# A change to a kernel

A Trainium2 kernel in Tile. Each change is traced through the code before it is run; then its result is given, and at the end why.

## The inputs

From the reference program:

~~~python
kernel_name = 'mk_gnn_ffn_d2_gnn_r8_2711c7'
~~~

The reference program's inputs, by name, type and shape:

~~~text
x: float32 [12500, 256]
src: int32 [212500]
dst: int32 [212500]
L0_gnn_W: float32 [256, 256]
L0_gnn_att_src: float32 [4, 64]
L0_gnn_att_dst: float32 [4, 64]
L0_gnn_bias: float32 [256]
L0_ffn_Wr: float32 [256, 8]
L0_ffn_br: float32 [8]
L0_ffn_W1: float32 [8, 256, 256]
L0_ffn_b1: float32 [8, 256]
L0_ffn_g1: float32 [8, 256]
L0_ffn_be1: float32 [8, 256]
L0_ffn_m1: float32 [8, 256]
L0_ffn_v1: float32 [8, 256]
L0_ffn_W2: float32 [8, 256, 256]
L0_ffn_b2: float32 [8, 256]
L0_ffn_g2: float32 [8, 256]
L0_ffn_be2: float32 [8, 256]
L0_ffn_m2: float32 [8, 256]
L0_ffn_v2: float32 [8, 256]
L0_ffn_Wo: float32 [8, 256, 256]
L0_ffn_bo: float32 [8, 256]
L1_gnn_W: float32 [256, 256]
L1_gnn_att_src: float32 [8, 32]
L1_gnn_att_dst: float32 [8, 32]
L1_gnn_bias: float32 [256]
L1_gnn_gamma: float32 [256]
L1_gnn_beta: float32 [256]
L1_ffn_W_gat: float32 [256, 16]
L1_ffn_att_src: float32 [4, 4]
L1_ffn_att_dst: float32 [4, 4]
L1_ffn_b_gat: float32 [16]
L1_ffn_ln_gamma: float32 [16]
L1_ffn_ln_beta: float32 [16]
L1_ffn_W1: float32 [4, 256, 512]
L1_ffn_b1: float32 [4, 512]
L1_ffn_W2: float32 [4, 512, 256]
L1_ffn_b2: float32 [4, 256]
L1_ffn_edge_index: int32 [2, 131072]
~~~

## The kernel

This version passes the check below. Parts that the changes do not touch are left out, as marked.

~~~python
from contextlib import ExitStack
import concourse.bass as bass
import concourse.tile as tile
from concourse import mybir
from concourse.bass import ds
F32 = mybir.dt.float32
BF16 = mybir.dt.bfloat16
I32 = mybir.dt.int32
AF = mybir.ActivationFunctionType
ALU = mybir.AluOpType
AX = mybir.AxisListType
PSUM = bass.MemoryType.PSUM
DRAM = bass.MemoryType.DRAM
N = 12500
D = 256
P = 128
NT = 125
NTILE = N // NT
NPAIR = NTILE // 2
E0 = 212500
R0, C0 = 125, 1700
EG = 131072
RG, CG = 128, 1024
T0 = 18
TG = 17
NTG = 66
NTH = 104
FP = 64
BP = 2560
NEG = -1.0e30
PADV = 255.0
SB0, SBG = 100, 128
def window(ap, dims):
    return bass.AP(ap.tensor, ap.offset, dims, runtime_checks=ap.runtime_checks)
class Graph:
    def __init__(self, H, W, T, E, blk, nblk):
        self.H, self.W, self.T, self.E = H, W, T, E
        self.C = W // H
        self.ROW = W + 2 * H
        self.blk, self.nblk = blk, nblk
        self.eps_den = None
def build(tc, d, out, stop=None, force_slow=False):
    nc = tc.nc
    ctx = ExitStack()
    with ctx:
        _build(ctx, tc, nc, d, out, stop, force_slow)
def _build(ctx, tc, nc, d, out, stop, force_slow):
    v, s, pe, gp, sy = nc.vector, nc.scalar, nc.tensor, nc.gpsimd, nc.sync
    s.preload_act_table_set("natural_log_exp_and_others")
    cp = ctx.enter_context(tc.tile_pool(name="const", bufs=1))
    dr = ctx.enter_context(tc.tile_pool(name="dram", bufs=1, space=DRAM))
    g0 = Graph(4, D, T0, E0, SB0, E0 // SB0)
    g1 = Graph(8, D, T0, E0, SB0, E0 // SB0)
    g2 = Graph(4, 16, TG, EG, SBG, EG // SBG)
    g0.tab = dr.tile([N, g0.ROW], F32, name="tab0")
    g1.tab = dr.tile([N, g1.ROW], F32, name="tab1")
    g2.tab = dr.tile([N, g2.ROW], F32, name="tab2")
    g0.srcp = g1.srcp = dr.tile([E0 + BP], I32, name="srcp0")
    g0.dlp = g1.dlp = dr.tile([FP + E0 + BP], BF16, name="dlp0")
    g2.srcp = dr.tile([EG + BP], I32, name="srcp2")
    g2.dlp = dr.tile([FP + EG + BP], BF16, name="dlp2")
    dst2 = dr.tile([EG + P], I32, name="dst2")
    dst0p = dr.tile([E0 + P], I32, name="dst0p")
    g0.dsti = g1.dsti = dst0p
    g2.dsti = dst2
    x2d = dr.tile([N, D], F32, name="x2d")
    x3d = dr.tile([N, D], F32, name="x3d")
    xt3d = dr.tile([NTILE + 1, P, 2 * NT], F32, name="xt3d")
    bmm = dr.tile([2, 4096], F32, name="bmm")
    ident = cp.tile([P, P], F32, name="ident")
    anti = cp.tile([P, P], F32, name="anti")
    iorow_i = cp.tile([P, P], I32, name="iorow_i")
    iocol_i = cp.tile([P, 1], I32, name="iocol_i")
    gp.iota(iorow_i, pattern=[[1, P]], base=0, channel_multiplier=0)
    gp.iota(iocol_i, pattern=[[1, 1]], base=0, channel_multiplier=1)
    iorow = cp.tile([P, P], F32, name="iorow")
    iocol = cp.tile([P, 2], F32, name="iocol")
# ... lines 78 to 81 left out
    rcol = cp.tile([P, 1], F32, name="rcol")
    v.tensor_scalar(rcol, iocol[:, 0:1], -1.0, float(P - 1), ALU.mult, ALU.add)
    v.tensor_scalar(anti, iorow, rcol, None, ALU.is_equal)
    iorb = cp.tile([P, 2, NT], BF16, name="iorb")
    v.tensor_copy(iorb[:, 0, :], iorow[:, :NT])
    v.tensor_scalar(iorb[:, 1, :], iorow[:, :NT], float(NT), None, ALU.add)
    ones = cp.tile([P, 1], F32, name="ones")
    v.memset(ones, 1.0)
    thr = cp.tile([P, 2], F32, name="thr")
    v.tensor_scalar(thr[:, 0:1], iocol[:, 0:1], float(NT), None, ALU.mult)
    v.tensor_scalar(thr[:, 1:2], iocol[:, 0:1], float(NT), float(NT), ALU.mult, ALU.add)
    zeros = cp.tile([P, T0], F32, name="zeros")
    v.memset(zeros, 0.0)
    eps5 = cp.tile([P, 1], F32, name="eps5")
    v.memset(eps5, 1e-5)
    def bcast(name, ap, n, rows=NT):
        t = cp.tile([rows, n], F32, name=name)
        sy.dma_start(t, ap.partition_broadcast(rows))
        return t
    def attw(g, name, w, asrc, adst):
        H, W = g.H, g.W
        wc = cp.tile([P, 2, g.ROW], F32, name=f"wc{name}")
        sy.dma_start(wc[:, :, 0:W], w.rearrange("(k p) c -> p k c", p=P))
        with tc.tile_pool(name=f"attw{name}", bufs=1) as tp:
            ab = tp.tile([P, 2, W], F32, name="ab")
            sy.dma_start(ab[:, 0, :], asrc.rearrange("h c -> (h c)").partition_broadcast(P))
            sy.dma_start(ab[:, 1, :], adst.rearrange("h c -> (h c)").partition_broadcast(P))
            for k in range(2):
                for q in range(2):
                    pr = tp.tile([P, W], F32, name=f"pr{k}{q}")
# ... lines 112 to 116 left out
    g0.wc = attw(g0, "0", d["L0_gnn_W"], d["L0_gnn_att_src"], d["L0_gnn_att_dst"])
    g1.wc = attw(g1, "1", d["L1_gnn_W"], d["L1_gnn_att_src"], d["L1_gnn_att_dst"])
    g2.wc = attw(g2, "2", d["L1_ffn_W_gat"], d["L1_ffn_att_src"], d["L1_ffn_att_dst"])
# ... lines 120 to 127 left out
    for g, nm in ((g0, "0"), (g1, "1"), (g2, "2")):
        g.prs = cp.tile([NT, NTILE, 3, 2 * g.H], BF16, name=f"prs{nm}")
    def pads(g, pp):
        pi = pp.tile([P, BP // P], I32, name="pi")
        pb = pp.tile([P, FP], BF16, name="pb")
        v.memset(pi, 0)
        v.memset(pb, PADV)
        sy.dma_start(g.srcp[ds(g.E, BP)].rearrange("(p f) -> p f", p=P), pi)
        sy.dma_start(g.dlp[ds(FP + g.E, BP)].rearrange("(p f) -> p f", p=P), pb[:, : BP // P])
        sy.dma_start(g.dlp[0:FP].rearrange("(o f) -> o f", o=1), pb[0:1, :])
        return pi
    def local_numbers(g, pp, df, rows, cols):
        q = pp.tile([rows, cols], F32, name="q")
        big = 1.5 * 2.0**23
        v.tensor_scalar(q, df, 1.0 / (2 * NT), -0.498, ALU.mult, ALU.add)
        v.tensor_scalar(q, q, big, None, ALU.add)
        v.tensor_scalar(q, q, big, None, ALU.subtract)
        dl = pp.tile([rows, cols], BF16, name="dl")
        v.scalar_tensor_tensor(dl, q, -2.0 * NT, df, ALU.mult, ALU.add)
        sy.dma_start(g.dlp[ds(FP, g.E)].rearrange("(p f) -> p f", f=cols), dl)
    def row_starts(g, pp, pps, df, rows, cols, nt, name):
        cmp = pp.tile([rows, NTH], F32, name="cmp")
        thrr = pp.tile([P, NTH], F32, name="thrr")
        v.tensor_scalar(thrr, iorow[:, :NTH], float(NT), None, ALU.mult)
        v.tensor_scalar(cmp, thrr[:rows], df[:, cols - 1 : cols], None, ALU.is_gt)
        pr = pps.tile([P, NTH], F32, name="ps")
        pe.matmul(pr[:NTH, 0:1], cmp, ones[:rows], start=True, stop=True)
        rf = pp.tile([NTH, 1], F32, name="rf")
        v.tensor_scalar(rf, pr[:NTH, 0:1], float(rows - 1), None, ALU.min)
        ri = pp.tile([NTH, 1], I32, name="ri")
        v.tensor_copy(ri, rf)
        rowi = pp.tile([NTH, cols], I32, name="rowi")
# ... lines 160 to 162 left out
        rowf = pp.tile([NTH, cols], F32, name="rowf")
        v.tensor_copy(rowf, rowi)
        cnt = pp.tile([NTH, 1], F32, name="cnt")
        v.tensor_scalar(rowf, rowf, thr[:NTH, 0:1], 0.0, ALU.is_lt, ALU.add, accum_out=cnt)
        rpc = pp.tile([NTH, 1], F32, name="rpc")
        v.scalar_tensor_tensor(rpc, rf, float(cols), cnt, ALU.mult, ALU.add)
        pr2 = pps.tile([P, NTH], F32, name="ps")
        pe.matmul(pr2[0:1, :], rpc, ident[:NTH, :NTH], start=True, stop=True)
        rpr = pp.tile([1, NTH], F32, name="rpr")
        v.tensor_copy(rpr, pr2[0:1, :])
        rpi = cp.tile([1, NTH], I32, name=f"rpi{name}")
        v.tensor_copy(rpi, rpr)
        win = 128.0 * g.T
        df1 = pp.tile([1, NTH], F32, name="df1")
        v.tensor_tensor(df1[:, :nt], rpr[:, 1 : nt + 1], rpr[:, 0:nt], ALU.subtract)
        ok = pp.tile([1, 4], F32, name="ok")
        mx = pp.tile([1, 2], F32, name="mx")
        v.tensor_reduce(mx[:, 0:1], df1[:, :nt], AX.X, ALU.max)
        v.tensor_scalar(ok[:, 0:1], mx[:, 0:1], win, None, ALU.is_le)
        df2 = pp.tile([1, NTH], F32, name="df2")
# ... lines 183 to 187 left out
    with tc.tile_pool(name="pre0", bufs=1) as pp, tc.tile_pool(name="pre0p", bufs=1, space=PSUM) as pps:
# ... lines 189 to 192 left out
        di = pp.tile([R0, C0], I32, name="di")
        sy.dma_start(di, d["dst"].rearrange("(p f) -> p f", f=C0))
        nx = pp.tile([R0, 1], I32, name="nx")
        v.memset(nx, N)
        sy.dma_start(nx[0 : R0 - 1], d["dst"].rearrange("(p f) -> p f", f=C0)[1:R0, 0:1])
        df = pp.tile([R0, C0 + 1], F32, name="df")
# ... lines 199 to 201 left out
        vio = pp.tile([R0, C0], F32, name="vio")
        viof = pp.tile([R0, 1], F32, name="viof")
        v.tensor_tensor(vio, df[:, 0:C0], df[:, 1 : C0 + 1], ALU.is_gt)
        v.tensor_reduce(viof, vio, AX.X, ALU.add)
        vps = pps.tile([1, 1], F32, name="vps")
        pe.matmul(vps, viof, ones[:R0], start=True, stop=True)
        rpi, ok = row_starts(g0, pp, pps, df[:, 0:C0], R0, C0, NTILE, "0")
        g0.rpi = g1.rpi = rpi
        v.tensor_scalar(ok[:, 3:4], vps, 0.0, None, ALU.is_equal)
        okm = pp.tile([1, 1], F32, name="okm")
        v.tensor_reduce(okm, ok, AX.X, ALU.min)
        flag0 = cp.tile([1, 1], I32, name="flag0")
# ... lines 214 to 216 left out
    with tc.tile_pool(name="sort", bufs=1) as pp, tc.tile_pool(name="sortp", bufs=2, space=PSUM) as pps:
        ei = d["L1_ffn_edge_index"]
        esrc = pp.tile([P, CG], I32, name="esrc")
        edst = pp.tile([P, CG], I32, name="edst")
        sy.dma_start(esrc, ei[0].rearrange("(p f) -> p f", f=CG))
        sy.dma_start(edst, ei[1].rearrange("(p f) -> p f", f=CG))
        ka = pp.tile([P, CG], F32, name="ka")
        kb = pp.tile([P, CG], F32, name="kb")
# ... lines 225 to 227 left out
        sgn = cp.tile([P, 8], F32, name="sgn")
        bit = pp.tile([P, 1], I32, name="bit")
# ... lines 230 to 232 left out
        sgx = cp.tile([P, 8], F32, name="sgx")
        v.tensor_tensor(sgx[:, 0:6], sgn[:, 0:6], sgn[:, 1:7], ALU.mult)
        v.tensor_scalar(sgx[:, 7:8], sgn[:, 0:1], -1.0, None, ALU.mult)
        cur = [ka, kb]
        def negate(view, sc=-1.0):
            v.tensor_scalar(view, view, sc, None, ALU.mult)
        def stage(j):
            a, b = cur
            av = a.rearrange("p (n two w) -> p n two w", two=2, w=1 << j)
            bv = b.rearrange("p (n two w) -> p n two w", two=2, w=1 << j)
            v.tensor_tensor(bv[:, :, 0, :], av[:, :, 0, :], av[:, :, 1, :], ALU.min)
            v.tensor_tensor(bv[:, :, 1, :], av[:, :, 0, :], av[:, :, 1, :], ALU.max)
            cur.reverse()
        def turn():
            a, b = cur
            for hlf in range(2):
                pt = pps.tile([P, 512], F32, name="pt")
                for q in range(4):
                    c = (hlf * 4 + q) * P
                    pe.transpose(pt[:, q * P : (q + 1) * P], a[:, c : c + P], ident)
                s.copy(b[:, hlf * 512 : (hlf + 1) * 512], pt)
            cur.reverse()
# ... lines 255 to 282 left out
        df = pp.tile([RG, CG], F32, name="df")
        v.tensor_copy(df, edst)
        local_numbers(g2, pp, df, RG, CG)
        rpi, ok = row_starts(g2, pp, pps, df, RG, CG, NTG, "2")
        g2.rpi = rpi
        v.tensor_copy(ok[:, 3:4], ok[:, 2:3])
        okm = pp.tile([1, 1], F32, name="okm")
        v.tensor_reduce(okm, ok, AX.X, ALU.min)
        flag2 = cp.tile([1, 1], I32, name="flag2")
        v.tensor_copy(flag2, okm)
        if force_slow:
            v.memset(flag2, 0)
    if stop == "pre":
        sy.dma_start(out[0:1, 0:104].bitcast(I32), g0.rpi)
        sy.dma_start(out[1:2, 0:104].bitcast(I32), g2.rpi)
        sy.dma_start(out[2:3, 0:1].bitcast(I32), flag0)
        sy.dma_start(out[3:4, 0:1].bitcast(I32), flag2)
        sy.dma_start(out[4 : 4 + 512].bitcast(I32).rearrange("a b -> (a b)"), dst2[0:EG])
        sy.dma_start(out[520 : 520 + 512].bitcast(I32).rearrange("a b -> (a b)"), g2.srcp[0:EG])
        return
    def rstd_of(sp, var, eps, name):
        n = var.shape[0]
        vp = sp.tile([n, 1], F32, name=f"vp{name}")
        v.tensor_scalar(vp, var, eps, None, ALU.add)
        y = sp.tile([n, 1], F32, name=f"ry{name}")
        s.activation(y, vp, AF.Ln)
        s.activation(y, y, AF.Exp, scale=-0.5)
        t = sp.tile([n, 1], F32, name=f"rt{name}")
        v.scalar_tensor_tensor(t, y, vp, y, ALU.mult, ALU.mult)
        v.tensor_scalar(t, t, -0.5, 1.5, ALU.mult, ALU.add)
        v.tensor_tensor(y, y, t, ALU.mult)
        return y
    def layernorm(sp, xt, name):
        n = xt.shape[0]
        st = sp.tile([n, 6], F32, name=f"bst{name}")
        v.bn_stats(st, xt)
        mv = sp.tile([n, 2], F32, name=f"bmv{name}")
        v.bn_aggr(mv, st)
        y = rstd_of(sp, mv[:, 1:2], 1e-5, name)
        xn = sp.tile([n, D], F32, name=f"xn{name}")
        v.tensor_scalar(xn, xt, mv[:, 0:1], y, ALU.subtract, ALU.mult)
        return xn
    def transposed(pm, xn, dst):
        pt = pm.tile([P, 2, NT], F32, name="mm")
        for k in range(2):
            pe.transpose(pt[:, k, :], xn[:, k * P : (k + 1) * P], ident[:NT, :NT])
        s.copy(dst, pt)
    def table(sp, pm, g, xT, i, static):
        pt = pm.tile([P, 512], F32, name="mm")
        for k in range(2):
            pe.matmul(pt[:NT, : g.ROW], xT[:, k, :], g.wc[:, k, :], start=(k == 0), stop=(k == 1))
        row = sp.tile([NT, g.ROW], F32, name="row")
        s.copy(row, pt[:NT, : g.ROW])
        sy.dma_start(g.tab[ds(i * NT, NT), :], row)
        if static:
            a = row[:, g.W : g.ROW]
            pr = g.prs[:, i]
            r1 = sp.tile([NT, 2 * g.H], F32, name="r1")
            v.tensor_copy(pr[:, 0, :], a)
            v.tensor_tensor(r1, a, pr[:, 0, :], ALU.subtract)
            v.tensor_copy(pr[:, 1, :], r1)
            v.tensor_tensor(pr[:, 2, :], r1, pr[:, 1, :], ALU.subtract)
    class FastPools:
        def __init__(self, c, g, rb=3):
            self.w = c.enter_context(tc.tile_pool(name="fw", bufs=2))
            self.r = c.enter_context(tc.tile_pool(name="fr", bufs=rb))
            self.po = c.enter_context(tc.tile_pool(name="fpo", bufs=1, space=PSUM))
            self.pc = c.enter_context(tc.tile_pool(name="fpc", bufs=1, space=PSUM))
            self.pu = c.enter_context(tc.tile_pool(name="fpu", bufs=2, space=PSUM))
            k = c.enter_context(tc.tile_pool(name="fk", bufs=1))
            H, T = g.H, g.T
            self.Q = [k.tile([P, 2, H, T], F32, name=f"Q{q}") for q in range(2)]
            self.z = [k.tile([P, 3 * H], F32, name=f"z{q}") for q in range(2)]
            self.fz = [k.tile([P, 3 * H], F32, name=f"fz{q}") for q in range(2)]
            self.S = [k.tile([2 * H, P + 1], F32, name=f"S{q}") for q in range(2)]
            for q in range(2):
                v.memset(self.Q[q], NEG)
                v.memset(self.z[q], 0.0)
                v.memset(self.fz[q], 0.0)
                v.memset(self.S[q], NEG)
    def agg_fast(fp, g, i):
        H, T, W, ROW, C = g.H, g.T, g.W, g.ROW, g.C
        par = i % 2
        idx = fp.w.tile([P, T + 1], I32, name="idx", bufs=4)
        v.tensor_copy(idx[0:1, T : T + 1], g.rpi[0:1, i : i + 1])
        st = sy.value_load(idx[0:1, T : T + 1], min_val=0, max_val=g.E)
        sy.dma_start(idx[:, 0:T], g.srcp[ds(st, P * T)].rearrange("(p t) -> p t", t=T))
        dlw = fp.w.tile([P, T + 2], BF16, name="dlw", bufs=3)
        sy.dma_start(dlw, window(g.dlp[ds(st + (FP - 1), P * T + 2)], [[T, P], [1, T + 2]]))
        drow = fp.w.tile([NT, P * T], BF16, name="drow")
        sy.dma_start(drow, g.dlp[ds(st + FP, P * T)].partition_broadcast(NT))
        R = fp.r.tile([P, T, ROW], F32, name="R")
        for t in range(T):
            gp.indirect_dma_start(
                out=R[:, t, :], out_offset=None, in_=g.tab[:, :],
                in_offset=bass.IndirectOffsetOnAxis(ap=idx[:, t : t + 1], axis=0))
        oht = drow.rearrange("p (e t) -> p e t", t=T)
        v.tensor_scalar(oht, oht, iocol[:NT, par : par + 1], None, ALU.is_equal)
        oh = fp.w.tile([P, T, NT], F32, name="oh")
        v.tensor_tensor(
            oh, dlw[:, 1 : T + 1].unsqueeze(2).to_broadcast([P, T, NT]),
            iorb[:, par, :].unsqueeze(1).to_broadcast([P, T, NT]), ALU.is_equal)
        ao = fp.po.tile([P, T, 2 * H], F32, name="ao")
# ... lines 386 to 388 left out
        aos = fp.w.tile([P, 2, H, T], F32, name="aos")
        s.copy(aos, ao.rearrange("p t (q h) -> p q h t", q=2))
        nb = fp.w.tile([P, T + 1], F32, name="nb")
        v.tensor_tensor(nb, dlw[:, 1 : T + 2], dlw[:, 0 : T + 1], ALU.not_equal)
        v.tensor_scalar(nb, nb, NEG, None, ALU.mult)
        Q, z, fz, S = (x[par] for x in (fp.Q, fp.z, fp.fz, fp.S))
        v.tensor_copy(Q[:, 0, :, 1:T], nb[:, 1:T].unsqueeze(1).to_broadcast([P, H, T - 1]))
        v.tensor_copy(Q[:, 1, :, 1:T], nb[:, T - 1 : 0 : -1].unsqueeze(1).to_broadcast([P, H, T - 1]))
        fm = fp.w.tile([P, 2, T], F32, name="fm")
        v.tensor_tensor_scan(fm[:, 0, :], nb[:, 0:T], zeros[:, :T], 0.0, ALU.add, ALU.min)
        v.tensor_tensor_scan(fm[:, 1, :], nb[:, T:0:-1], zeros[:, :T], 0.0, ALU.add, ALU.min)
        ib = fp.w.tile([P, 1], F32, name="ib")
        v.tensor_reduce(ib, nb[:, 1:T], AX.X, ALU.min)
        v.tensor_tensor(
            fz.rearrange("p (a h) -> p a h", h=H)[:, 0:3:2, :],
            nb[:, 0 : T + 1 : T].unsqueeze(2).to_broadcast([P, 2, H]),
            ib.unsqueeze(2).to_broadcast([P, 2, H]), ALU.add)
        pc = fp.pc.tile([P, 2, P], F32, name="pc")
        pe.matmul(pc[: 2 * H, 0, :], fz[:, 0 : 2 * H], ident, start=True, stop=False)
        pe.matmul(pc[: 2 * H, 0, :], fz[:, H : 3 * H], anti, start=False, stop=True)
        fs = fp.w.tile([2 * H, P], F32, name="fs")
        s.copy(fs, pc[: 2 * H, 0, :])
        asc = fp.w.tile([P, 2, H, T], F32, name="asc")
        s.copy(asc[:, 0], R[:, :, W : W + H].rearrange("p t h -> p h t"))
        s.copy(asc[:, 1], R[:, ::-1, W : W + H].rearrange("p t h -> p h t"))
        sc = fp.w.tile([P, 2, H, T], F32, name="sc")
        v.tensor_tensor_scan(
            sc.rearrange("p a h t -> p (a h t)"), Q.rearrange("p a h t -> p (a h t)"),
            asc.rearrange("p a h t -> p (a h t)"), NEG, ALU.add, ALU.max)
        v.tensor_copy(z.rearrange("p (a h) -> p a h", h=H)[:, 0:3:2, :], sc[:, :, :, T - 1])
        pe.matmul(pc[: 2 * H, 1, :], z[:, 0 : 2 * H], ident, start=True, stop=False)
        pe.matmul(pc[: 2 * H, 1, :], z[:, H : 3 * H], anti, start=False, stop=True)
        v.tensor_tensor_scan(S[:, 1 : P + 1], fs, pc[: 2 * H, 1, :], NEG, ALU.add, ALU.max)
        pc2 = fp.pc.tile([P, 2 * H], F32, name="pc2")
        pe.matmul(pc2[:, 0:H], S[:, 0:P], ident[: 2 * H, 0:H], start=True, stop=True)
        srv = fp.w.tile([2 * H, P], F32, name="srv")
        s.copy(srv, S[:, P - 1 :: -1])
        pe.matmul(pc2[:, H : 2 * H], srv, ident[: 2 * H, H : 2 * H], start=True, stop=True)
        c2 = fp.w.tile([P, 2, H, T], F32, name="c2")
        v.tensor_tensor(
            c2, fm.unsqueeze(2).to_broadcast([P, 2, H, T]),
            pc2.rearrange("p (a h) -> p a h", a=2).unsqueeze(3).to_broadcast([P, 2, H, T]), ALU.add)
        v.tensor_tensor(sc, sc, c2, ALU.max)
        seg = fp.w.tile([P, H, T], F32, name="seg")
        v.tensor_tensor(seg, sc[:, 0], sc[:, 1, :, ::-1], ALU.max)
        v.tensor_tensor(seg, seg, aos[:, 0], ALU.max)
        v.tensor_tensor(seg, seg, aos[:, 1], ALU.add)
        v.scalar_tensor_tensor(seg, seg, 0.2, seg, ALU.mult, ALU.max)
        e2 = c2
        v.tensor_tensor(e2[:, 0], asc[:, 0], aos[:, 1], ALU.add)
        v.tensor_tensor(e2[:, 1], aos[:, 0], aos[:, 1], ALU.add)
        v.scalar_tensor_tensor(e2, e2, 0.2, e2, ALU.mult, ALU.max)
        v.tensor_tensor(e2, e2, seg.unsqueeze(1).to_broadcast([P, 2, H, T]), ALU.subtract)
        s.activation(R[:, :, W:ROW].rearrange("p t a -> p a t"), e2.rearrange("p a h t -> p (a h) t"), AF.Exp)
        v.scalar_tensor_tensor(
            R[:, :, W + H : ROW], nb[:, 0:T].unsqueeze(2).to_broadcast([P, T, H]), 0.0,
            R[:, :, W + H : ROW], ALU.is_lt, ALU.mult)
        Rh = R[:, :, 0:W].rearrange("p t (h c) -> p t h c", h=H)
        v.tensor_tensor(Rh, Rh, R[:, :, W : W + H].unsqueeze(3).to_broadcast([P, T, H, C]), ALU.mult)
        U = fp.pu.tile([P, ROW], F32, name="U")
        for t in range(T):
            pe.matmul(U[:NT], oh[:, t, :], R[:, t, :], start=(t == 0), stop=(t == T - 1))
        return U[:NT]
    class SlowPools:
        def __init__(self, c):
            self.w = c.enter_context(tc.tile_pool(name="sw", bufs=1))
            self.p = c.enter_context(tc.tile_pool(name="sp", bufs=1, space=PSUM))
            k = c.enter_context(tc.tile_pool(name="sk", bufs=1))
            self.base = k.tile([P, 1], F32, name="base")
    def slow_ranges(g, c, name):
        k = c.enter_context(tc.tile_pool(name="srk", bufs=1))
        rng = k.tile([1, 2 * NTH], I32, name=f"rng{name}")
        nb, blk = g.nblk, g.blk
        rows = R0 if g is not g2 else RG
        per = nb // rows
        with tc.tile_pool(name="sr", bufs=1) as pp, tc.tile_pool(name="srp", bufs=1, space=PSUM) as pps:
            di = pp.tile([rows, per, blk], I32, name="di")
            sy.dma_start(di, g.dsti[0 : g.E].rearrange("(p a b) -> p a b", a=per, b=blk))
            df = pp.tile([rows, per, blk], F32, name="df")
            v.tensor_copy(df, di)
            for q, op in enumerate((ALU.max, ALU.min)):
                bm = pp.tile([rows, per], F32, name=f"bm{q}")
                v.tensor_reduce(bm, df, AX.X, op)
                sy.dma_start(bmm[q, 0:nb].rearrange("(p a) -> p a", a=per), bm)
            b1 = pp.tile([NTH, nb], F32, name="b1")
            b2 = pp.tile([NTH, nb], F32, name="b2")
            sy.dma_start(b1, bmm[0, 0:nb].partition_broadcast(NTH))
            sy.dma_start(b2, bmm[1, 0:nb].partition_broadcast(NTH))
            v.tensor_scalar(b1, b1, thr[:NTH, 0:1], None, ALU.is_ge)
            v.tensor_scalar(b2, b2, thr[:NTH, 1:2], None, ALU.is_lt)
            v.tensor_tensor(b1, b1, b2, ALU.mult)
            ii = pp.tile([NTH, nb], I32, name="ii")
            gp.iota(ii, pattern=[[1, nb]], base=0, channel_multiplier=0)
            io = pp.tile([NTH, nb], F32, name="io")
            v.tensor_copy(io, ii)
            lh = pp.tile([NTH, 2], F32, name="lh")
            v.scalar_tensor_tensor(b2, io, 1.0, b1, ALU.add, ALU.mult)
            v.tensor_reduce(lh[:, 1:2], b2, AX.X, ALU.max)
            v.tensor_scalar(io, io, -1.0, 8192.0, ALU.mult, ALU.add)
            v.tensor_tensor(b2, io, b1, ALU.mult)
            v.tensor_reduce(lh[:, 0:1], b2, AX.X, ALU.max)
            v.tensor_scalar(lh[:, 0:1], lh[:, 0:1], -1.0, 8192.0, ALU.mult, ALU.add)
            v.tensor_tensor(lh[:, 0:1], lh[:, 0:1], lh[:, 1:2], ALU.min)
            for q in range(2):
                pr = pps.tile([1, NTH], F32, name="pr")
                pe.matmul(pr, lh[:, q : q + 1], ident[:NTH, :NTH], start=True, stop=True)
                v.tensor_copy(rng[:, q * NTH : (q + 1) * NTH], pr)
        return rng
    def agg_slow(sl, g, i, rng, own):
        H, W, ROW, C, B = g.H, g.W, g.ROW, g.C, g.blk
# ... lines 499 to 501 left out
        nmx = w.tile([NT, H], F32, name="nmx")
        v.memset(nmx, NEG)
        acc = w.tile([NT, ROW], F32, name="acc")
        v.memset(acc, 0.0)
        def block(e):
            si = w.tile([B, 1], I32, name="si")
            sy.dma_start(si, g.srcp[ds(e * B, B)].rearrange("(p o) -> p o", o=1))
            di = w.tile([B, 1], I32, name="sdi")
            sy.dma_start(di, g.dsti[ds(e * B, B)].rearrange("(p o) -> p o", o=1))
            R = w.tile([B, ROW], F32, name="sR")
# ... lines 512 to 514 left out
            rel = w.tile([B, 1], F32, name="rel")
            v.tensor_copy(rel, di)
            v.tensor_tensor(rel, rel, sl.base[:B], ALU.subtract)
            oh = w.tile([B, NT], F32, name="soh")
            v.tensor_scalar(oh, iorow[:B, :NT], rel, None, ALU.is_equal)
            return R, oh
        with tc.For_i(lo, hi, 1) as e:
            R, oh = block(e)
            ohm = w.tile([B, NT], F32, name="ohm")
            v.tensor_scalar(ohm, oh, -NEG, NEG, ALU.mult, ALU.add)
            for h in range(H):
                X = w.tile([B, NT], F32, name="X")
                v.scalar_tensor_tensor(X, oh, R[:, W + h : W + h + 1], ohm, ALU.mult, ALU.add)
                px = sl.p.tile([NT, B], F32, name="px")
                pe.transpose(px, X, ident[:B, :B])
                mx = w.tile([NT, 1], F32, name="smx")
# ... lines 531 to 533 left out
        adm = w.tile([NT, 2 * H], F32, name="adm")
# ... lines 535 to 538 left out
        es = w.tile([NT, H], F32, name="es")
# ... lines 540 to 543 left out
        with tc.For_i(lo, hi, 1) as e:
            R, oh = block(e)
            pt = sl.p.tile([NT, B], F32, name="px")
            pe.transpose(pt, oh, ident[:B, :B])
            ohT = w.tile([NT, B], F32, name="ohT")
            v.tensor_copy(ohT, pt)
            pa = sl.p.tile([B, 2 * H], F32, name="pa")
            pe.matmul(pa, ohT, adm, start=True, stop=True)
            ee = w.tile([B, H], F32, name="ee")
# ... lines 553 to 559 left out
            pu = sl.p.tile([NT, W + H], F32, name="spu")
# ... lines 561 to 563 left out
    def load_own(sp, g, i):
        own = sp.tile([NT, g.ROW], F32, name="own")
        sy.dma_start(own, g.tab[ds(i * NT, NT), :])
        return own
    def normalised(sp, g, U, own):
        H, W, ROW, C = g.H, g.W, g.ROW, g.C
        dw = sp.tile([NT, 2 * H], F32, name="dw")
        s.copy(dw, U[:, W:ROW])
        ws = sp.tile([NT, H], F32, name="ws")
        v.scalar_tensor_tensor(ws, dw[:, 0:H], 0.0, dw[:, H : 2 * H], ALU.is_equal, ALU.add)
        tot = sp.tile([NT, H], F32, name="tot")
# ... lines 575 to 578 left out
        y = sp.tile([NT, W], F32, name=f"y{W}")
# ... lines 580 to 584 left out
    w0 = ctx.enter_context(tc.tile_pool(name="w0", bufs=1))
    E8 = 8
    W1 = w0.tile([P, E8, 2, D], F32, name="W1")
    W2 = w0.tile([P, E8, 2, D], F32, name="W2")
    Wo = w0.tile([P, E8, 2, D], F32, name="Wo")
    for t, n in ((W1, "L0_ffn_W1"), (W2, "L0_ffn_W2"), (Wo, "L0_ffn_Wo")):
        sy.dma_start(t, d[n].rearrange("e (k p) c -> p e k c", p=P))
    Wr = w0.tile([P, 2, E8], F32, name="Wr")
    sy.dma_start(Wr, d["L0_ffn_Wr"].rearrange("(k p) e -> p k e", p=P))
    bo = w0.tile([E8, D], F32, name="bo")
    sy.dma_start(bo, d["L0_ffn_bo"])
    bn = []
    with tc.tile_pool(name="bn", bufs=1) as tp, tc.tile_pool(name="bnp", bufs=1, space=PSUM) as tps:
        for l in "12":
            ld = {}
            for q in ("b", "g", "be", "m", "v"):
                t = tp.tile([16, P], F32, name=f"{q}{l}")
                sy.dma_start(t, d[f"L0_ffn_{q}{l}"].rearrange("e (j p) -> (e j) p", p=P))
                ld[q] = t
            sd = tp.tile([16, P], F32, name=f"sd{l}")
# ... lines 605 to 607 left out
            t = tp.tile([16, P], F32, name=f"t{l}")
# ... lines 609 to 616 left out
            pt = tps.tile([P, 2, 16], F32, name="pt")
            pe.transpose(pt[:, 0, :], sd, ident[:16, :16])
            pe.transpose(pt[:, 1, :], ld["b"], ident[:16, :16])
            sb = w0.tile([P, 2, 16], F32, name=f"bn{l}")
            v.tensor_copy(sb, pt)
            bn.append(sb)
    def softmax8(sp, lg):
        mx = sp.tile([NT, 1], F32, name="gmx")
        v.tensor_reduce(mx, lg, AX.X, ALU.max)
        v.tensor_scalar(mx, mx, -1.0, None, ALU.mult)
        ex = sp.tile([NT, E8], F32, name="gex")
        sm = sp.tile([NT, 1], F32, name="gsm")
        s.activation(ex, lg, AF.Exp, bias=mx, accum_out=sm)
        v.reciprocal(sm, sm)
        v.tensor_scalar(ex, ex, sm, None, ALU.mult)
        return ex
    def ffn0(sp, pm, xT, x1):
        gw = []
        for k in range(2):
            pg = pm.tile([P, 512], F32, name="mm")
            for c in range(2):
                pe.matmul(pg[:NT, :E8], xT[:, c, k * NT : (k + 1) * NT], Wr[:, c, :], start=(c == 0), stop=(c == 1))
            lg = sp.tile([NT, E8], F32, name="lg")
            v.tensor_tensor(lg, pg[:NT, :E8], brb, ALU.add)
            w = softmax8(sp, lg)
            gw.append(w)
            pw = pm.tile([P, 512], F32, name="mm")
            pe.transpose(pw[:E8, :NT], w, ident[:NT, :NT])
            wT = sp.tile([E8, NT], F32, name="wT")
            s.copy(wT, pw[:E8, :NT])
            pb = pm.tile([P, 512], F32, name="mm")
            pe.matmul(pb[:NT, :D], wT, bo, start=True, stop=True)
            v.tensor_tensor(x1[k], x1[k], pb[:NT, :D], ALU.add)
        for e in range(E8):
            h = xT
            for l, W in enumerate((W1, W2)):
                hn = sp.tile([P, 2, 2 * NT], F32, name=f"hid{l}", bufs=2)
                for j in range(2):
                    ph = pm.tile([P, 512], F32, name="mm")
                    for c in range(2):
                        pe.matmul(ph[:, : 2 * NT], W[:, e, c, j * P : (j + 1) * P], h[:, c, :], start=(c == 0), stop=(c == 1))
                    q = 2 * e + j
                    s.activation(hn[:, j, :], ph[:, : 2 * NT], AF.Relu, bias=bn[l][:, 1, q : q + 1], scale=bn[l][:, 0, q : q + 1])
                h = hn
            for k in range(2):
                po = pm.tile([P, 512], F32, name="mm")
                for c in range(2):
                    pe.matmul(po[:NT, :D], h[:, c, k * NT : (k + 1) * NT], Wo[:, e, c, :], start=(c == 0), stop=(c == 1))
                v.scalar_tensor_tensor(x1[k], po[:NT, :D], gw[k][:, e : e + 1], x1[k], ALU.mult, ALU.add)
    with tc.tile_pool(name="p0", bufs=3) as sp, tc.tile_pool(name="p0p", bufs=4, space=PSUM) as pm:
        for i in range(NTILE):
            xt = sp.tile([NT, D], F32, name="xt")
            sy.dma_start(xt, d["x"][ds(i * NT, NT), :])
            xn = layernorm(sp, xt, "a")
            xT = sp.tile([P, 2, NT], F32, name="xT")
            transposed(pm, xn, xT)
            table(sp, pm, g0, xT, i, True)
    def phase1_pair(sp, pm, pr, agg, static):
        xT = sp.tile([P, 2, 2 * NT], F32, name="xTp", bufs=2)
        x1 = []
        for k in range(2):
            i = pr * 2 + k
            xt = sp.tile([NT, D], F32, name="xt")
            sy.dma_start(xt, d["x"][ds(i * NT, NT), :])
            own = load_own(sp, g0, i)
            U = agg(i, own)
            y = normalised(sp, g0, U, own)
            v.tensor_tensor(xt, xt, bias0, ALU.add)
            xr = sp.tile([NT, D], F32, name="x1", bufs=4)
            v.tensor_tensor(xr, xt, y, ALU.add)
            xn = layernorm(sp, xr, "a")
            transposed(pm, xn, xT[:, :, k * NT : (k + 1) * NT])
            x1.append(xr)
        ffn0(sp, pm, xT, x1)
        for k in range(2):
            i = pr * 2 + k
            sy.dma_start(x2d[ds(i * NT, NT), :], x1[k])
            xn = layernorm(sp, x1[k], "a")
            xTk = sp.tile([P, 2, NT], F32, name="xTk")
            transposed(pm, xn, xTk)
            table(sp, pm, g1, xTk, i, static)
    def phase2_tile(sp, pm, i, agg, static):
        xt = sp.tile([NT, D], F32, name="xt")
        sy.dma_start(xt, x2d[ds(i * NT, NT), :])
        own = load_own(sp, g1, i)
        U = agg(i, own)
        y = normalised(sp, g1, U, own)
        v.tensor_tensor(y, y, bias1, ALU.add)
        yn = layernorm(sp, y, "a")
        v.tensor_tensor(yn, yn, gam1, ALU.mult)
        v.tensor_tensor(xt, xt, bet1, ALU.add)
        x3 = sp.tile([NT, D], F32, name="x3")
        v.tensor_tensor(x3, xt, yn, ALU.add)
        sy.dma_start(x3d[ds(i * NT, NT), :], x3)
        xn = layernorm(sp, x3, "a")
        xTk = sp.tile([P, 2, NT], F32, name="xTk")
        transposed(pm, xn, xTk)
        sy.dma_start(xt3d[ds(i, 1)].rearrange("o p f -> (o p) f"), xTk.rearrange("p k f -> p (k f)"))
        table(sp, pm, g2, xTk, i, static)
    fl0 = nc.values_load(flag0[0:1, 0:1], min_val=0, max_val=1)
    with tc.If(fl0 > 0) as cmp:
        with ExitStack() as c:
            fp = FastPools(c, g0, 3)
            sp = c.enter_context(tc.tile_pool(name="s1", bufs=2))
            pm = c.enter_context(tc.tile_pool(name="pm1", bufs=3, space=PSUM))
            for pr in range(NPAIR):
                phase1_pair(sp, pm, pr, lambda i, own: agg_fast(fp, g0, i), True)
        if stop != "p1":
            with ExitStack() as c:
                fp = FastPools(c, g1, 3)
                sp = c.enter_context(tc.tile_pool(name="s2", bufs=2))
                pm = c.enter_context(tc.tile_pool(name="pm2", bufs=3, space=PSUM))
                for i in range(NTILE):
                    phase2_tile(sp, pm, i, lambda i, own: agg_fast(fp, g1, i), True)
    with cmp.Else():
        with ExitStack() as c:
            rng = slow_ranges(g0, c, "0")
            sl = SlowPools(c)
            sp = c.enter_context(tc.tile_pool(name="s1", bufs=2))
            pm = c.enter_context(tc.tile_pool(name="pm1", bufs=3, space=PSUM))
            def agg_s(g):
                def f(i, own):
                    u = agg_slow(sl, g, i, rng, own)
                    v.tensor_scalar(sl.base, sl.base, float(NT), None, ALU.add)
                    return u
                return f
            v.memset(sl.base, 0.0)
            with tc.For_i(0, NPAIR, 1) as pr:
                phase1_pair(sp, pm, pr, agg_s(g0), False)
            v.memset(sl.base, 0.0)
            with tc.For_i(0, NTILE, 1) as i:
                phase2_tile(sp, pm, i, agg_s(g1), False)
    if stop == "p1":
        with tc.tile_pool(name="dbg", bufs=2) as sp:
            for i in range(NTILE):
                t = sp.tile([NT, D], F32, name="t")
                sy.dma_start(t, x2d[ds(i * NT, NT), :])
                sy.dma_start(out[ds(i * NT, NT), :], t)
        return
    if stop == "p2":
        with tc.tile_pool(name="dbg", bufs=2) as sp:
            for i in range(NTILE):
                t = sp.tile([NT, D], F32, name="t")
                sy.dma_start(t, x3d[ds(i * NT, NT), :])
                sy.dma_start(out[ds(i * NT, NT), :], t)
        return
    g2.eps_den = 1e-16
    w1 = ctx.enter_context(tc.tile_pool(name="w1", bufs=1))
    E4 = 4
    V1 = w1.tile([P, E4, 2, 512], F32, name="V1")
    V2 = w1.tile([P, E4, 4, D], F32, name="V2")
    sy.dma_start(V1, d["L1_ffn_W1"].rearrange("e (k p) c -> p e k c", p=P))
    sy.dma_start(V2, d["L1_ffn_W2"].rearrange("e (k p) c -> p e k c", p=P))
    b2 = w1.tile([E4, D], F32, name="b2")
    sy.dma_start(b2, d["L1_ffn_b2"])
    b1 = w1.tile([P, 16], F32, name="b1")
    with tc.tile_pool(name="b1t", bufs=1) as tp, tc.tile_pool(name="b1p", bufs=1, space=PSUM) as tps:
        t = tp.tile([16, P], F32, name="t")
        sy.dma_start(t, d["L1_ffn_b1"].rearrange("e (j p) -> (e j) p", p=P))
        pt = tps.tile([P, 16], F32, name="pt")
        pe.transpose(pt, t, ident[:16, :16])
        v.tensor_copy(b1, pt)
    lt = w1.tile([NT, E4, E4], F32, name="lt")
# ... lines 780 to 782 left out
    def gates(sp, g, U, own):
        if U is None:
            y = sp.tile([NT, 16], F32, name="y16")
            rd = 1.0 / (1.0 + 1e-16)
            v.tensor_scalar(y, own[:, 0:16], rd, None, ALU.mult)
        else:
            y = normalised(sp, g, U, own)
        v.tensor_tensor(y, y, bgat, ALU.add)
        st = sp.tile([NT, 6], F32, name="gst")
        v.bn_stats(st, y)
        mv = sp.tile([NT, 2], F32, name="gmv")
# ... lines 794 to 798 left out
        sco = sp.tile([NT, E4], F32, name="sco")
        v.tensor_reduce(sco, y.rearrange("p (h e) -> p e h", h=4), AX.X, ALU.add)
        v.tensor_scalar(sco, sco, 0.25, None, ALU.mult)
        sa = sco.unsqueeze(2).to_broadcast([NT, E4, E4])
        sb = sco.unsqueeze(1).to_broadcast([NT, E4, E4])
        gt = sp.tile([NT, E4, E4], F32, name="gt")
        eq = sp.tile([NT, E4, E4], F32, name="eq")
        v.tensor_tensor(gt, sb, sa, ALU.is_gt)
        v.tensor_tensor(eq, sb, sa, ALU.is_equal)
        v.tensor_tensor(eq, eq, lt, ALU.mult)
        v.tensor_tensor(gt, gt, eq, ALU.add)
        rk = sp.tile([NT, E4], F32, name="rk")
        v.tensor_reduce(rk, gt, AX.X, ALU.add)
        mx = sp.tile([NT, 1], F32, name="gmx")
        v.tensor_reduce(mx, sco, AX.X, ALU.max)
        v.tensor_scalar(mx, mx, -1.0, None, ALU.mult)
        ex = sp.tile([NT, E4], F32, name="gex4")
        s.activation(ex, sco, AF.Exp, bias=mx)
        v.scalar_tensor_tensor(ex, rk, 1.5, ex, ALU.is_lt, ALU.mult)
        sm = sp.tile([NT, 1], F32, name="gsm")
        v.tensor_reduce(sm, ex, AX.X, ALU.add)
        v.reciprocal(sm, sm)
        v.tensor_scalar(ex, ex, sm, None, ALU.mult)
        return ex
    def phase3_pair(sp, pm, pr, agg):
        xT = sp.tile([P, 2, 2 * NT], F32, name="xTp")
        acc, gw = [], []
        for k in range(2):
            i = pr * 2 + k
            sy.dma_start(
                xT[:, :, k * NT : (k + 1) * NT],
                xt3d[ds(i, 1)].rearrange("o p (k f) -> (o p) k f", k=2))
            xt = sp.tile([NT, D], F32, name="xt", bufs=4)
            sy.dma_start(xt, x3d[ds(i * NT, NT), :])
            own = load_own(sp, g2, i)
            U = agg(i, own)
            w = gates(sp, g2, U, own)
            gw.append(w)
            pw = pm.tile([P, 512], F32, name="mm")
            pe.transpose(pw[:E4, :NT], w, ident[:NT, :NT])
            wT = sp.tile([E4, NT], F32, name="wT")
            s.copy(wT, pw[:E4, :NT])
            pb = pm.tile([P, 512], F32, name="mm")
            pe.matmul(pb[:NT, :D], wT, b2, start=True, stop=True)
            v.tensor_tensor(xt, xt, pb[:NT, :D], ALU.add)
            acc.append(xt)
        for e in range(E4):
            hh = sp.tile([P, 4, 2 * NT], F32, name="hh", bufs=2)
            for j in range(4):
                ph = pm.tile([P, 512], F32, name="mm")
                for c in range(2):
                    pe.matmul(ph[:, : 2 * NT], V1[:, e, c, j * P : (j + 1) * P], xT[:, c, :], start=(c == 0), stop=(c == 1))
                s.activation(hh[:, j, :], ph[:, : 2 * NT], AF.Gelu, bias=b1[:, 4 * e + j : 4 * e + j + 1])
            for k in range(2):
                po = pm.tile([P, 512], F32, name="mm")
                for c in range(4):
                    pe.matmul(po[:NT, :D], hh[:, c, k * NT : (k + 1) * NT], V2[:, e, c, :], start=(c == 0), stop=(c == 3))
                v.scalar_tensor_tensor(acc[k], po[:NT, :D], gw[k][:, e : e + 1], acc[k], ALU.mult, ALU.add)
        for k in range(2):
            sy.dma_start(out[ds((pr * 2 + k) * NT, NT), :], acc[k])
    fl2 = nc.values_load(flag2[0:1, 0:1], min_val=0, max_val=1)
    if not force_slow:
        v2 = cp.tile([1, 1], I32, name="flagb")
        v.tensor_tensor(v2, flag0, flag2, ALU.mult)
        fl2 = nc.values_load(v2[0:1, 0:1], min_val=0, max_val=1)
    with tc.If(fl2 > 0) as cmp:
        with ExitStack() as c:
            fp = FastPools(c, g2, 3)
            sp = c.enter_context(tc.tile_pool(name="s3", bufs=2))
            pm = c.enter_context(tc.tile_pool(name="pm3", bufs=3, space=PSUM))
            for pr in range(NPAIR):
                phase3_pair(sp, pm, pr, lambda i, own: agg_fast(fp, g2, i) if i < NTG else None)
    with cmp.Else():
        with ExitStack() as c:
            rng = slow_ranges(g2, c, "2")
            sl = SlowPools(c)
            sp = c.enter_context(tc.tile_pool(name="s3", bufs=2))
            pm = c.enter_context(tc.tile_pool(name="pm3", bufs=3, space=PSUM))
            def agg_s2(i, own):
                u = agg_slow(sl, g2, i, rng, own)
                v.tensor_scalar(sl.base, sl.base, float(NT), None, ALU.add)
                return u
            v.memset(sl.base, 0.0)
            with tc.For_i(0, NPAIR, 1) as pr:
                phase3_pair(sp, pm, pr, agg_s2)
_INS = [
    "x", "src", "dst", "L0_gnn_W", "L0_gnn_att_src", "L0_gnn_att_dst", "L0_gnn_bias", "L0_ffn_Wr", "L0_ffn_br",
# ... lines 886 to 891 left out
def kernel(**inputs):
    import numpy as np
    import concourse.bacc as bacc
    from concourse.bass_utils import run_bass_kernel_spmd
    nc = bacc.Bacc("TRN2", target_bir_lowering=False, num_devices=1)
    arrays, d = {}, {}
    for name in _INS:
        a = np.ascontiguousarray(inputs[name])
        arrays[f"in_{name}"] = a
        d[name] = nc.dram_tensor(f"in_{name}", a.shape, mybir.dt.from_np(a.dtype), kind="ExternalInput").ap()
    out = nc.dram_tensor("out", (N, D), F32, kind="ExternalOutput").ap()
    with tile.TileContext(nc) as tc:
        build(tc, d, out)
    r = run_bass_kernel_spmd(nc, [arrays], core_ids=[0])
    return r.results[0]["out"]
~~~

## The check

Each version is built for the chip and then run in the instruction-level simulator with its race detector on. The run must end, and the outputs must be finite and agree with the reference within bounds. A version can fail by a data race, a semaphore race, a deadlock, NaN or inf, wrong values, a read of memory that it has not written, or a refusal by the build. The simulator fills memory that was never written with NaN and refuses most reads of bytes that still belong to an earlier tile. Tile gives a tile its slot at its first write; tiles of one tag take their slots in the order in which the code first writes them, while other ready work may be reordered; a deadlock over slots is found when the kernel is built. The race detector takes semaphore waits and drains, with what follows from them, as order. Queue order serves between TensorE's matmuls and transposes, except in the row-tile case below; on another engine it does not order a compute instruction's write after an earlier compute instruction's read, whatever the distance. It also counts as data races, when nothing orders them, two engines on one PSUM bank and 32-partition quadrant, reads included; two matmuls from different row tiles of one tiling mode into one bank and quadrant; and two Pool instructions in which different Q7 cores both read or both write the same 16 partitions, the cores being counted from each operand's start partition. A wait on an engine's compute instruction covers its earlier compute instructions. Most reads of SBUF or PSUM bytes last written under another tensor's name are refused, padding included.

## Change 1, to the kernel above

~~~diff
--- before.py
+++ after.py
@@ -346,7 +346,7 @@
         def __init__(self, c, g, rb=3):
             self.w = c.enter_context(tc.tile_pool(name="fw", bufs=2))
             self.r = c.enter_context(tc.tile_pool(name="fr", bufs=rb))
-            self.po = c.enter_context(tc.tile_pool(name="fpo", bufs=1, space=PSUM))
+            self.po = c.enter_context(tc.tile_pool(name="fpo", bufs=2, space=PSUM))
             self.pc = c.enter_context(tc.tile_pool(name="fpc", bufs=1, space=PSUM))
             self.pu = c.enter_context(tc.tile_pool(name="fpu", bufs=2, space=PSUM))
             k = c.enter_context(tc.tile_pool(name="fk", bufs=1))
@@ -360,7 +360,7 @@
                 v.memset(self.z[q], 0.0)
                 v.memset(self.fz[q], 0.0)
                 v.memset(self.S[q], NEG)
-    def agg_fast(fp, g, i):
+    def agg_pre(fp, g, i):
         H, T, W, ROW, C = g.H, g.T, g.W, g.ROW, g.C
         par = i % 2
         idx = fp.w.tile([P, T + 1], I32, name="idx", bufs=4)
@@ -403,11 +403,15 @@
             fz.rearrange("p (a h) -> p a h", h=H)[:, 0:3:2, :],
             nb[:, 0 : T + 1 : T].unsqueeze(2).to_broadcast([P, 2, H]),
             ib.unsqueeze(2).to_broadcast([P, 2, H]), ALU.add)
-        pc = fp.pc.tile([P, 2, P], F32, name="pc")
-        pe.matmul(pc[: 2 * H, 0, :], fz[:, 0 : 2 * H], ident, start=True, stop=False)
-        pe.matmul(pc[: 2 * H, 0, :], fz[:, H : 3 * H], anti, start=False, stop=True)
+        pc = fp.pc.tile([P, 2 * P + 2 * H], F32, name="pc")
+        pe.matmul(pc[: 2 * H, 0 * P : 1 * P], fz[:, 0 : 2 * H], ident, start=True, stop=False)
+        pe.matmul(pc[: 2 * H, 0 * P : 1 * P], fz[:, H : 3 * H], anti, start=False, stop=True)
         fs = fp.w.tile([2 * H, P], F32, name="fs")
-        s.copy(fs, pc[: 2 * H, 0, :])
+        s.copy(fs, pc[: 2 * H, 0 * P : 1 * P])
+        return dict(i=i, R=R, oh=oh, aos=aos, nb=nb, fm=fm, fs=fs, pc=pc, Q=Q, z=z, S=S)
+    def agg_chain(fp, g, m):
+        H, T, W, ROW, C = g.H, g.T, g.W, g.ROW, g.C
+        R, aos, nb, fm, fs, pc, Q, z, S = (m[k] for k in ("R", "aos", "nb", "fm", "fs", "pc", "Q", "z", "S"))
         asc = fp.w.tile([P, 2, H, T], F32, name="asc")
         s.copy(asc[:, 0], R[:, :, W : W + H].rearrange("p t h -> p h t"))
         s.copy(asc[:, 1], R[:, ::-1, W : W + H].rearrange("p t h -> p h t"))
@@ -416,10 +420,10 @@
             sc.rearrange("p a h t -> p (a h t)"), Q.rearrange("p a h t -> p (a h t)"),
             asc.rearrange("p a h t -> p (a h t)"), NEG, ALU.add, ALU.max)
         v.tensor_copy(z.rearrange("p (a h) -> p a h", h=H)[:, 0:3:2, :], sc[:, :, :, T - 1])
-        pe.matmul(pc[: 2 * H, 1, :], z[:, 0 : 2 * H], ident, start=True, stop=False)
-        pe.matmul(pc[: 2 * H, 1, :], z[:, H : 3 * H], anti, start=False, stop=True)
-        v.tensor_tensor_scan(S[:, 1 : P + 1], fs, pc[: 2 * H, 1, :], NEG, ALU.add, ALU.max)
-        pc2 = fp.pc.tile([P, 2 * H], F32, name="pc2")
+        pe.matmul(pc[: 2 * H, 1 * P : 2 * P], z[:, 0 : 2 * H], ident, start=True, stop=False)
+        pe.matmul(pc[: 2 * H, 1 * P : 2 * P], z[:, H : 3 * H], anti, start=False, stop=True)
+        v.tensor_tensor_scan(S[:, 1 : P + 1], fs, pc[: 2 * H, 1 * P : 2 * P], NEG, ALU.add, ALU.max)
+        pc2 = pc[:, 2 * P :]
         pe.matmul(pc2[:, 0:H], S[:, 0:P], ident[: 2 * H, 0:H], start=True, stop=True)
         srv = fp.w.tile([2 * H, P], F32, name="srv")
         s.copy(srv, S[:, P - 1 :: -1])
@@ -443,12 +447,31 @@
         v.scalar_tensor_tensor(
             R[:, :, W + H : ROW], nb[:, 0:T].unsqueeze(2).to_broadcast([P, T, H]), 0.0,
             R[:, :, W + H : ROW], ALU.is_lt, ALU.mult)
-        Rh = R[:, :, 0:W].rearrange("p t (h c) -> p t h c", h=H)
-        v.tensor_tensor(Rh, Rh, R[:, :, W : W + H].unsqueeze(3).to_broadcast([P, T, H, C]), ALU.mult)
+    def agg_bulk(fp, g, m):
+        H, T, W, ROW, C = g.H, g.T, g.W, g.ROW, g.C
+        R, oh = m["R"], m["oh"]
+        for t in range(0, T, 6):
+            n = min(6, T - t)
+            Rh = R[:, t : t + n, 0:W].rearrange("p t (h c) -> p t h c", h=H)
+            v.tensor_tensor(Rh, Rh, R[:, t : t + n, W : W + H].unsqueeze(3).to_broadcast([P, n, H, C]), ALU.mult)
         U = fp.pu.tile([P, ROW], F32, name="U")
         for t in range(T):
             pe.matmul(U[:NT], oh[:, t, :], R[:, t, :], start=(t == 0), stop=(t == T - 1))
         return U[:NT]
+    def pipelined(fp, g, nt, ahead=2):
+        pre, ready = {}, {}
+        def agg(i, own):
+            if i >= nt:
+                return None
+            for j in range(i, min(i + ahead + 1, nt)):
+                if j not in pre:
+                    pre[j] = agg_pre(fp, g, j)
+            for j in range(i, min(i + ahead, nt)):
+                if j not in ready:
+                    ready[j] = agg_chain(fp, g, pre[j])
+            m = pre.pop(i)
+            return agg_bulk(fp, g, m)
+        return agg
     class SlowPools:
         def __init__(self, c):
             self.w = c.enter_context(tc.tile_pool(name="sw", bufs=1))
@@ -671,7 +694,7 @@
             xT = sp.tile([P, 2, NT], F32, name="xT")
             transposed(pm, xn, xT)
             table(sp, pm, g0, xT, i, True)
-    def phase1_pair(sp, pm, pr, agg, static):
+    def phase1_edges(sp, pm, pr, agg):
         xT = sp.tile([P, 2, 2 * NT], F32, name="xTp", bufs=2)
         x1 = []
         for k in range(2):
@@ -687,6 +710,8 @@
             xn = layernorm(sp, xr, "a")
             transposed(pm, xn, xT[:, :, k * NT : (k + 1) * NT])
             x1.append(xr)
+        return xT, x1
+    def phase1_nodes(sp, pm, pr, xT, x1, static):
         ffn0(sp, pm, xT, x1)
         for k in range(2):
             i = pr * 2 + k
@@ -719,15 +744,21 @@
             fp = FastPools(c, g0, 3)
             sp = c.enter_context(tc.tile_pool(name="s1", bufs=2))
             pm = c.enter_context(tc.tile_pool(name="pm1", bufs=3, space=PSUM))
-            for pr in range(NPAIR):
-                phase1_pair(sp, pm, pr, lambda i, own: agg_fast(fp, g0, i), True)
+            agg = pipelined(fp, g0, NTILE)
+            prev = None
+            for pr in range(NPAIR + 1):
+                cur = phase1_edges(sp, pm, pr, agg) if pr < NPAIR else None
+                if prev is not None:
+                    phase1_nodes(sp, pm, pr - 1, *prev, True)
+                prev = cur
         if stop != "p1":
             with ExitStack() as c:
                 fp = FastPools(c, g1, 3)
                 sp = c.enter_context(tc.tile_pool(name="s2", bufs=2))
                 pm = c.enter_context(tc.tile_pool(name="pm2", bufs=3, space=PSUM))
+                agg = pipelined(fp, g1, NTILE)
                 for i in range(NTILE):
-                    phase2_tile(sp, pm, i, lambda i, own: agg_fast(fp, g1, i), True)
+                    phase2_tile(sp, pm, i, agg, True)
     with cmp.Else():
         with ExitStack() as c:
             rng = slow_ranges(g0, c, "0")
@@ -742,7 +773,7 @@
                 return f
             v.memset(sl.base, 0.0)
             with tc.For_i(0, NPAIR, 1) as pr:
-                phase1_pair(sp, pm, pr, agg_s(g0), False)
+                phase1_nodes(sp, pm, pr, *phase1_edges(sp, pm, pr, agg_s(g0)), False)
             v.memset(sl.base, 0.0)
             with tc.For_i(0, NTILE, 1) as i:
                 phase2_tile(sp, pm, i, agg_s(g1), False)
@@ -866,8 +897,9 @@
             fp = FastPools(c, g2, 3)
             sp = c.enter_context(tc.tile_pool(name="s3", bufs=2))
             pm = c.enter_context(tc.tile_pool(name="pm3", bufs=3, space=PSUM))
+            agg = pipelined(fp, g2, NTG)
             for pr in range(NPAIR):
-                phase3_pair(sp, pm, pr, lambda i, own: agg_fast(fp, g2, i) if i < NTG else None)
+                phase3_pair(sp, pm, pr, agg)
     with cmp.Else():
         with ExitStack() as c:
             rng = slow_ranges(g2, c, "2")
~~~

### Trace

1. The diff, hunk by hunk.
   - `fpo` goes from `bufs=1` to `bufs=2`: one more PSUM slot for `ao`.
   - `agg_fast` is split. `agg_pre` covers idx, loads, gathers, `oh`, `ao`, `aos`, `nb`, the `Q` copies, `fm`, `fz` and the first `pc` group.
   - `pc` becomes `[P, 2*P + 2*H]`, and `pc2` becomes a view of its tail instead of its own tile.
   - `agg_chain` takes the scans, `S`, `c2`, `seg`, the exp and the multiply of `R`'s last columns.
   - `agg_bulk` takes the message multiply, cut into pieces of 6 along t, and the `U` matmuls.
   - `pipelined` issues `agg_pre` up to i+2 and `agg_chain` up to i+1.
   - Phase 1 is split into edges and nodes, with nodes one pair late. The slow branch calls both in turn. Phases 2 and 3 use the new `agg`.

2. PSUM space. `ao` is at most 18·16·4 = 1152 bytes, so one bank, times 2. `pc` with H=8 is (256+16)·4 = 1088 bytes, so one bank, times 1. `U` with ROW=272 is 1088 bytes, times 2. `mm` has 3 slots. The sum is 2+1+2+3 = 8 banks, which is exactly PSUM. The old split was 1+2+2+3 = 8, so the extra `ao` bank is paid for by folding `pc2` into `pc`.

3. Can the merged bank lose an accumulation? The groups in `pc` run one after another: `fz` (start, stop), then `z` (start, stop), then the two `pc2` matmuls, each `start=True, stop=True`. The Trainium skill's PSUM page says a `first_mm` clears bits over the bank, not data, so finished columns keep their values. The second `pc2` matmul follows the first one complete and adds nothing to it. `fs` and the scan read `pc` before later groups, under one tile's dependency tracking. No partial sum is open across a start.

4. The `agg_bulk` pieces. For T=18: t = 0, 6, 12 with n=6. For T=17: 0, 6, 12 with n = 6, 6, 5. All T rows of `R` are covered once. Each piece reads `R[..., W:W+H]`, which the chain's exp wrote. The sum is unchanged.

5. Phase 1 delay. Edges of pair pr+1 are issued before nodes of pair pr. `x1` has `bufs=4`, and two pairs hold 4 tiles; `xTp` has `bufs=2`, and two pairs hold 2. At pr+2, the slot's previous users are nodes of pr, coded earlier. At `pr == NPAIR` only `prev` runs. `g0.tab` is not written by the nodes, which write `g1.tab`. The order holds.

6. First trip of `pipelined`, i=0, nt=100, ahead=2. The first loop gives j = 0, 1, 2: `agg_pre(0)`, `agg_pre(1)`, `agg_pre(2)`. The second gives `agg_chain(0)`, `agg_chain(1)`. Then `agg_bulk(0)`. So three pre parts stand in program order before the first chain. At i=1: pre(3), chain(2), bulk(1). At i=50: pre(52), chain(51), bulk(50). At i=99 nothing new is issued except bulk(99).

7. Which state is per parity? `Q, z, fz, S = (x[par] for x in (fp.Q, fp.z, fp.fz, fp.S))` with `par = i % 2`, two copies each. Apart from the memsets in `FastPools`, `z` and `S` are written only in the chain. `fz` is both written and read inside pre. `Q` is written in pre (`v.tensor_copy(Q[:, 0, :, 1:T], nb[:, 1:T]...)`) and read in the chain by the scan. In the steady state at i=50, pre(52) writes `Q[0]` and chain(51) reads `Q[1]`, last written by pre(51): correct. At i=0, pre(2) writes `Q[0]` ahead of chain(0), which reads `Q[0]`. In program order chain(0) therefore scans with tile 2's boundaries, and its read depends on pre(2)'s copy.

8. Can pre(2) issue that copy before chain(0)? Its source is `nb`, a tile of `fp.w`, whose pool is `bufs=2`, with no override: `nb = fp.w.tile([P, T + 1], F32, name="nb")`. nb(0) and nb(1) take the two slots. nb(2)'s first write, the `not_equal`, needs nb(0)'s slot released, and a tile's release depends on all its accessors.

9. Who accesses nb(0) last? `agg_chain(0)`: `v.scalar_tensor_tensor(R[:, :, W + H : ROW], nb[:, 0:T]..., R[:, :, W + H : ROW], ...)`. That line overwrites what `s.activation(R[:, :, W:ROW]..., e2..., AF.Exp)` wrote, so it waits for `e2`. `e2` subtracts `seg`, `seg` comes from `sc`, and `sc` comes from the scan over `Q[0]`.

10. Closing the chain of waits. Scan(0) waits for pre(2)'s copy into `Q[0]`; the copy waits for nb(2); nb(2) waits for release of nb(0); the release waits for chain(0)'s multiply on `R`; the multiply waits for scan(0). This is a cycle. Could reordering break it? Moving chain(0) ahead is what the read-after-write on `Q[0]` forbids, since pre(2)'s copy precedes it in code. No slot choice helps: nb(1) is read in chain(1), and chain(1) itself stands behind chain(0), as step 11 shows.

11. Could nb(2) get nb(1)'s slot instead? nb(1) is freed only after chain(1), whose `R` multiply needs `pc`(1). `pc` has `bufs=1`, so pc(1)'s first write waits for pc(0), which chain(0) still writes and reads. So chain(1) also stands behind chain(0), and that way out is shut too.

12. Are the other tags alone cyclic? `pc`(1) waits on chain(0), which alone does not need pc(1). `oh`(2) waits on bulk(0) and `aos`(2) on chain(0); neither feeds `Q`. `idx` has 4, `dlw` 3 and `R` 3 slots for three live tiles. Only the `Q`/`nb` pair makes the loop. Lines 386 to 388 (the `ao` matmuls) are left out, but no arm of the cycle passes through them.

13. Weighing. The phase 1 fast branch builds agg(0) with this order, and phases 2 and 3 repeat it. The cycle is structural, independent of input and schedule, and slot deadlocks are found at build time. Were the slots larger, chain(0) would still use tile 2's boundaries and give wrong weights in tile 0, but that lies behind the deadlock. The forecast is a deadlock over the `nb` slots at build.

Verdict before the run: it deadlocks (chance of passing: 4 in 100).

### Result

The version deadlocked.

~~~text
DeadlockException: Deadlock detected!
Tile oh_4667 (needed by I-4668, InstTensorTensor from kernel.py::382) is waiting for a slot of tag 'oh' (without tag= or offset=, a tile's tag is its name) of pool 'fw' (bufs=2); all of that tag's slots are held by oh_4373, oh_4520.
Tile nb_4726 (needed by I-4727, InstTensorTensor from kernel.py::392) is waiting for a slot of tag 'nb' (without tag= or offset=, a tile's tag is its name) of pool 'fw' (bufs=2); all of that tag's slots are held by nb_4432, nb_4579.
Tile pc_4590 (needed by I-4591, InstMatmult from kernel.py::407) is waiting for a slot of tag 'pc' (without tag= or offset=, a tile's tag is its name) of pool 'fpc' (bufs=1); all of that tag's slots are held by pc_4443.
Tile aos_4724 (needed by I-4725, InstTensorCopy from kernel.py::390) is waiting for a slot of tag 'aos' (without tag= or offset=, a tile's tag is its name) of pool 'fw' (bufs=2); all of that tag's slots are held by aos_4430, aos_4577.
Tile xt_5085 (needed by I-5086, InstDMACopy from kernel.py::703) is waiting for a slot of tag 'xt' (without tag= or offset=, a tile's tag is its name) of pool 's1' (bufs=2); all of that tag's slots are held by xt_4297, xt_4851.
Tile own_5087 (needed by I-5088, InstDMACopy from kernel.py::589) is waiting for a slot of tag 'own' (without tag= or offset=, a tile's tag is its name) of pool 's1' (bufs=2); all of that tag's slots are held by own_4299, own_4853.
Tile ao_5163 (needed by I-5164, InstMatmult from kernel.py::388) is waiting for a slot of tag 'ao' (without tag= or offset=, a tile's tag is its name) of pool 'fpo' (bufs=2); all of that tag's slots are held by ao_4669, ao_4929.
Tile dlw_5334 (needed by I-5335, InstDMACopy from kernel.py::371) is waiting for a slot of tag 'dlw' (without tag= or offset=, a tile's tag is its name) of pool 'fw' (bufs=3); all of that tag's slots are held by dlw_4607, dlw_4867, dlw_5101.
[cut]
~~~

## Why change 1 failed

Another version passed the same check. Against the failing version (the hunks that bear on the fault; 4 others are left out):

~~~diff
--- before.py
+++ after.py
@@ -378,23 +378,19 @@
                 in_offset=bass.IndirectOffsetOnAxis(ap=idx[:, t : t + 1], axis=0))
         oht = drow.rearrange("p (e t) -> p e t", t=T)
         v.tensor_scalar(oht, oht, iocol[:NT, par : par + 1], None, ALU.is_equal)
-        oh = fp.w.tile([P, T, NT], F32, name="oh")
-        v.tensor_tensor(
-            oh, dlw[:, 1 : T + 1].unsqueeze(2).to_broadcast([P, T, NT]),
-            iorb[:, par, :].unsqueeze(1).to_broadcast([P, T, NT]), ALU.is_equal)
         ao = fp.po.tile([P, T, 2 * H], F32, name="ao")
         for t in range(T):
             for q in range(3):
                 pe.matmul(ao[:, t, :], oht[:, :, t], g.prs[:, i, q, :], start=(q == 0), stop=(q == 2))
-        aos = fp.w.tile([P, 2, H, T], F32, name="aos")
+        aos = fp.w.tile([P, 2, H, T], F32, name="aos", bufs=3)
         s.copy(aos, ao.rearrange("p t (q h) -> p q h t", q=2))
-        nb = fp.w.tile([P, T + 1], F32, name="nb")
+        nb = fp.w.tile([P, T + 1], F32, name="nb", bufs=3)
         v.tensor_tensor(nb, dlw[:, 1 : T + 2], dlw[:, 0 : T + 1], ALU.not_equal)
         v.tensor_scalar(nb, nb, NEG, None, ALU.mult)
         Q, z, fz, S = (x[par] for x in (fp.Q, fp.z, fp.fz, fp.S))
         v.tensor_copy(Q[:, 0, :, 1:T], nb[:, 1:T].unsqueeze(1).to_broadcast([P, H, T - 1]))
         v.tensor_copy(Q[:, 1, :, 1:T], nb[:, T - 1 : 0 : -1].unsqueeze(1).to_broadcast([P, H, T - 1]))
-        fm = fp.w.tile([P, 2, T], F32, name="fm")
+        fm = fp.w.tile([P, 2, T], F32, name="fm", bufs=3)
         v.tensor_tensor_scan(fm[:, 0, :], nb[:, 0:T], zeros[:, :T], 0.0, ALU.add, ALU.min)
         v.tensor_tensor_scan(fm[:, 1, :], nb[:, T:0:-1], zeros[:, :T], 0.0, ALU.add, ALU.min)
         ib = fp.w.tile([P, 1], F32, name="ib")
~~~

The loop is in the first trip of `pipelined`: with `ahead=2`, `agg_pre` for tiles 0, 1 and 2 stands in the code before `agg_chain` for tile 0. `Q` has two copies, chosen by `par = i % 2`, so `v.tensor_copy(Q[:, 0, :, 1:T], ...)` of tile 2 writes the copy that tile 0's scan reads later in code; Tile orders the scan after it. That copy needs tile 2's `nb`. Tag `nb` has two slots, held by `nb_4432` and `nb_4579`, likely tiles 0 and 1. Tile 0's is freed only after `agg_chain`'s multiply with `nb[:, 0:T]`, which needs the exp, hence the scan. Scan, copy, slot, multiply, scan: closed.

The message names the `nb` wait but not the `Q` edge, which comes from the code. The waits on `oh`, `aos` and `pc` are most likely consequences: nothing printed makes tile 0's chain depend on the tiles waiting there.

`nb = fp.w.tile([P, T + 1], F32, name="nb", bufs=3)` cures the cycle: tile 2 takes a free slot, and tile 3's `nb` waits on a chain coded earlier. That a slot is given at first write comes from the check's terms, and that both `nb` slots were held comes from the message; that a slot is freed only after all of its tile's accessors is how Tile makes its releases, which neither of them prints.

The early overwrite of `Q` stays in the passing version.

On a chip. The build stops while the instructions are being ordered, so no program exists and nothing reaches a chip.

The trace in hindsight. The forecast was right. Step 10 decided it, joining the `Q` order of step 7 to the two `nb` slots of steps 8 and 9. Recounted: PSUM 2+1+2+3 = 8 banks, `ao` 18·16·4 = 1152 bytes, `pc` 272·4 = 1088 bytes.

The message confirms the full `nb` tag with two holders and the full `pc` tag with one; it does not print the `Q` edge. Step 13's second fault, "chain(0) would still use tile 2's boundaries", is still in the passing version, which has larger slots and the same copies. Its further claim of "wrong weights in tile 0" was shown by no run: that version passed, so any error there stayed within the bounds. How far the boundaries of tiles 0 and 2 differ depends on inputs not printed.

To carry over. When a loop is software-pipelined so that a prepare stage runs two tiles ahead, compare that distance with the slots of each tag held until the later stage, and check whether state kept per parity is rewritten before the stage that reads it.
